# A change to a kernel

A Trainium2 kernel in Tile for eight cores. Each change is traced through the code before it is run; then its result is given, and at the end why.

## The inputs

From the reference program:

~~~python
kernel_name = 'mk_adaln_d2_jaxref_r8_fe2360'
~~~

The reference program's inputs, by name, type and shape, before any split over the cores:

~~~text
L0_attn_x: bfloat16 [8, 512, 128]
L0_attn_w_qkv: bfloat16 [384, 128]
L0_attn_w_proj: bfloat16 [128, 128]
L0_attn_b_proj: bfloat16 [128]
L0_ffn_gamma: bfloat16 [128]
L0_ffn_beta: bfloat16 [128]
L0_ffn_Wg: bfloat16 [8, 128]
L0_ffn_W1: bfloat16 [8, 128, 512]
L0_ffn_b1: bfloat16 [8, 512]
L0_ffn_W2: bfloat16 [8, 512, 128]
L0_ffn_b2: bfloat16 [8, 128]
L0_c: bfloat16 [8, 128]
L0_wmod: bfloat16 [128, 768]
L1_attn_Wq: bfloat16 [128, 128]
L1_attn_bq: bfloat16 [128]
L1_attn_Wk: bfloat16 [128, 128]
L1_attn_bk: bfloat16 [128]
L1_attn_Wv: bfloat16 [128, 1024]
L1_attn_bv: bfloat16 [1024]
L1_attn_gamma: bfloat16 [128]
L1_attn_beta: bfloat16 [128]
L1_ffn_gate_w: bfloat16 [8, 128]
L1_ffn_expert_w: bfloat16 [8, 128, 128]
L1_c: bfloat16 [8, 128]
L1_wmod: bfloat16 [128, 768]
~~~

## The kernel

This version passes the check below.

~~~python
import contextlib
import concourse.tile as tile
from concourse import mybir
import concourse.bass as bass
F32 = mybir.dt.float32
BF = mybir.dt.bfloat16
U32 = mybir.dt.uint32
I32 = mybir.dt.int32
A = mybir.AluOpType
AF = mybir.ActivationFunctionType
ET = mybir.EngineType
X = mybir.AxisListType.X
R8 = ("core_a", "core_b", "hbm")
PIECES = ((0, 1), (2,), (3,))
BOUND = 40.0
def input_shard_spec():
    return {
        "L0_attn_x": (R8, None, None),
        "L0_c": (R8, None),
        "L1_c": (R8, None),
    }
def kernel(tc, ins, outs):
    nc = tc.nc
    V, S, G, T, Y = nc.vector, nc.scalar, nc.gpsimd, nc.tensor, nc.sync
    with contextlib.ExitStack() as st:
        sp = st.enter_context(tc.sbuf_pool(name="sb", bufs=1))
        hp = st.enter_context(tc.sbuf_pool(name="hid", bufs=6))
        tp = st.enter_context(tc.sbuf_pool(name="tail", bufs=3))
        prp = st.enter_context(tc.sbuf_pool(name="pr", bufs=2))
        pp = st.enter_context(tc.psum_pool(name="ps", bufs=1))
        def sb(shape, dt, name):
            return sp.tile(shape, dt, name=name)
        def psb(dt=F32):
            return pp.tile([128, 512], dt, name="b1", tag="b1", bufs=2)
        def psy(shape=(128, 512), dt=F32):
            return pp.tile(list(shape), dt, name="y1", tag="y", bufs=2)
        def psu(shape=(128, 1024), dt=F32):
            return pp.tile(list(shape), dt, name="u1", tag="up", bufs=2)
        ms = st.enter_context(contextlib.ExitStack())
        ms.enter_context(tc.manual_schedule(engines={ET.PE, ET.DVE, ET.Activation, ET.Pool}))
        xt = sb([128, 4, 128], BF, "xt")
        cc_ = sb([128, 2], BF, "cc_")
        wmod = sb([128, 2, 768], BF, "wmod")
        wqkv = sb([128, 3, 128], BF, "wqkv")
        wpr = sb([128, 128], BF, "wpr")
        W1 = sb([128, 8, 512], BF, "W1")
        W2 = sb([128, 8, 4, 128], BF, "W2")
        rows = sb([8, 2, 128], BF, "rows")
        b1r = sb([128, 4096], BF, "b1r")
        b2r = sb([8, 128], BF, "b2r")
        colb = sb([128, 6], BF, "colb")
        bqv = sb([128, 1152], BF, "bqv")
        wq = sb([128, 2, 128], BF, "wq")
        wv = sb([128, 1024], BF, "wv")
        ew = sb([128, 8, 128], BF, "ew")
        def col(i, n):
            Y.dma_start(out=colb[:, i:i + 1], in_=ins[n].rearrange("(d a) -> d a", a=1))
        V.memset(b1r[:], 0.0)
        V.memset(bqv[:], 0.0)
        S.dma_start(out=xt[:], in_=ins["L0_attn_x"][0].rearrange("(c p) d -> p c d", p=128))
        Y.dma_start(out=cc_[:, 0:1], in_=ins["L0_c"].rearrange("a d -> d a"))
        Y.dma_start(out=wmod[:, 0, :], in_=ins["L0_wmod"][:, :])
        col(0, "L0_ffn_gamma")
        col(1, "L0_ffn_beta")
        S.dma_start(out=wqkv[:], in_=ins["L0_attn_w_qkv"].rearrange("(j p) d -> p j d", p=128))
        Y.dma_start(out=cc_[:, 1:2], in_=ins["L1_c"].rearrange("a d -> d a"))
        Y.dma_start(out=wmod[:, 1, :], in_=ins["L1_wmod"][:, :])
        S.dma_start(out=wpr[:], in_=ins["L0_attn_w_proj"][:, :])
        col(4, "L0_attn_b_proj")
        S.dma_start(out=W1[:, 0:4], in_=ins["L0_ffn_W1"][0:4].rearrange("e d f -> d e f"))
        Y.dma_start(out=b1r[0:1, :], in_=ins["L0_ffn_b1"].rearrange("(a e) f -> a (e f)", a=1))
        col(2, "L1_attn_gamma")
        col(3, "L1_attn_beta")
        Y.dma_start(out=W1[:, 4:8], in_=ins["L0_ffn_W1"][4:8].rearrange("e d f -> d e f"))
        Y.dma_start(out=rows[:, 0, :], in_=ins["L0_ffn_Wg"][:, :])
        Y.dma_start(out=wq[:, 0, :], in_=ins["L1_attn_Wq"][:, :])
        Y.dma_start(out=wq[:, 1, :], in_=ins["L1_attn_Wk"][:, :])
        Y.dma_start(out=bqv[0:1, 0:128], in_=ins["L1_attn_bq"].rearrange("(a d) -> a d", a=1))
        Y.dma_start(out=bqv[0:1, 128:1152], in_=ins["L1_attn_bv"].rearrange("(a d) -> a d", a=1))
        Y.dma_start(out=W2[:, 0:4], in_=ins["L0_ffn_W2"][0:4].rearrange("e (k p) d -> p e k d", p=128))
        Y.dma_start(out=wv[:], in_=ins["L1_attn_Wv"][:, :])
        Y.dma_start(out=b2r[:], in_=ins["L0_ffn_b2"][:, :])
        Y.dma_start(out=W2[:, 4:8], in_=ins["L0_ffn_W2"][4:8].rearrange("e (k p) d -> p e k d", p=128))
        Y.dma_start(out=ew[:], in_=ins["L1_ffn_expert_w"].rearrange("e f h -> f e h"))
        Y.dma_start(out=rows[:, 1, :], in_=ins["L1_ffn_gate_w"][:, :])
        S.preload_act_table_set("natural_log_exp_and_others")
        ident = sb([128, 128], BF, "ident")
        mask = sb([128, 128], BF, "mask")
        e127 = sb([128, 1], F32, "e127")
        eps = sb([128, 2], F32, "eps")
        mhalf = sb([128, 2], F32, "mhalf")
        mone = sb([128, 1], F32, "mone")
        L127 = sb([128, 128], BF, "L127")
        onesb = sb([128, 128], BF, "onesb")
        rowc = sb([128, 1], F32, "rowc")
        iota8 = sb([128, 8], U32, "iota8")
        hsel = sb([128, 2, 8], BF, "hsel")
        n0 = sb([128, 4, 128], BF, "n0")
        n1 = sb([128, 4, 128], BF, "n1")
        va = sb([128, 4, 129], BF, "va")
        vp = sb([128, 4, 8, 17], BF, "vp")
        wqp = sb([128, 2, 8, 32], BF, "wqp")
        ind = sb([128, 34], BF, "ind")
        x3n = [sb([128, 128], BF, "x3n%d" % c) for c in range(4)]
        V.memset(ident[:], 0.0)
        V.memset(mask[:], 1.0)
        V.memset(e127[:], 0.0)
        V.memset(eps[:, 0:1], 1e-5)
        V.memset(eps[:, 1:2], 1e-6)
        V.memset(mhalf[:], -0.5)
        V.memset(mone[:], -1.0)
        V.memset(L127[:], 0.0)
        V.memset(L127[:, 127:128], 1.0)
        V.memset(onesb[:], 1.0)
        V.memset(rowc[:], 0.0)
        V.memset(hsel[:], 1.0)
        V.memset(n0[:, :, 127:128], 1.0)
        V.memset(n1[:, :, 127:128], 1.0)
        V.memset(va[:, :, 128:129], 1.0)
        V.memset(vp[:, :, :, 16:17], 1.0)
        V.memset(wqp[:], 0.0)
        V.memset(ind[:], 0.0)
        for c in range(4):
            V.memset(x3n[c][:, 127:128], 1.0)
        def pool_consts():
            G.iota(iota8[:], pattern=[[1, 8]], base=0, channel_multiplier=0)
            mk3 = mask[:].rearrange("p (b e) -> p b e", e=8)
            G.affine_select(out=mk3, in_=mk3, pattern=[[-8, 16], [0, 8]], compare_op=A.is_ge, fill=0.0, base=0, channel_multiplier=1)
            G.affine_select(out=mk3, in_=mk3, pattern=[[8, 16], [0, 8]], compare_op=A.is_ge, fill=0.0, base=7, channel_multiplier=-1)
            G.affine_select(out=hsel[:], in_=hsel[:], pattern=[[128, 2], [-32, 8]], compare_op=A.is_ge, fill=0.0, base=0, channel_multiplier=1)
            G.affine_select(out=hsel[:], in_=hsel[:], pattern=[[-128, 2], [32, 8]], compare_op=A.is_ge, fill=0.0, base=15, channel_multiplier=-1)
            for j in range(4):
                G.affine_select(out=rowc[:], in_=rowc[:], pattern=[[0, 1]], compare_op=A.not_equal, fill=1.0, base=-32 * j - 16, channel_multiplier=1)
            G.affine_select(out=wqp[:, 1, :, 16:17], in_=wqp[:, 1, :, 16:17], pattern=[[0, 8], [0, 1]], compare_op=A.not_equal, fill=1.0, base=-127, channel_multiplier=1)
        G.affine_select(out=ident[:], in_=ident[:], pattern=[[-1, 128]], compare_op=A.not_equal, fill=1.0, base=0, channel_multiplier=1)
        G.affine_select(out=e127[:], in_=e127[:], pattern=[[0, 1]], compare_op=A.not_equal, fill=1.0, base=-127, channel_multiplier=1)
        silh = sb([128, 2, 2], BF, "silh")
        mod = [sb([128, 6], F32, "mod%d" % l) for l in range(2)]
        modp = [sb([128, 2], F32, "modp%d" % l) for l in range(2)]
        gg = [sb([128, 2], F32, "gg%d" % l) for l in range(2)]
        rb = [sb([128, 3, 128], F32, "rb%d" % l) for l in range(2)]
        ENG = (V, G)
        sc = [sb([128, 2], F32, "sc%d" % l) for l in range(2)]
        def mod_exp(l):
            ENG[l].tensor_scalar(out=sc[l][:, 0:1], in0=cc_[:, l:l + 1], scalar1=-80.0, scalar2=None, op0=A.max)
            S.activation(out=sc[l][:, 1:2], in_=sc[l][:, 0:1], func=AF.Exp, scale=-1.0)
        def mod_silu(l):
            E = ENG[l]
            sd = sb([128, 2], F32, "sd%d" % l)
            E.tensor_scalar(out=sd[:, 0:1], in0=sc[l][:, 1:2], scalar1=1.0, scalar2=None, op0=A.add)
            sil = sb([128, 1], F32, "sil%d" % l)
            if l == 0:
                V.reciprocal(out=sd[:, 1:2], in_=sd[:, 0:1])
            else:
                G.tensor_tensor(out=sd[:, 1:2], in0=sd[:, 0:1], in1=mone[:], op=A.pow)
            E.tensor_tensor(out=sil[:], in0=sd[:, 1:2], in1=cc_[:, l:l + 1], op=A.mult)
            E.tensor_copy(out=silh[:, l, 0:1], in_=sil[:])
            E.tensor_tensor(out=silh[:, l, 1:2], in0=sil[:], in1=silh[:, l, 0:1], op=A.subtract)
        def mod_mm(l):
            mp = pp.tile([128, 6, 2], F32, name="y1", tag="y", bufs=2)
            for j in range(6):
                T.matmul(mp[:, j, :], lhsT=wmod[:, l, j * 128:(j + 1) * 128], rhs=silh[:, l, :], start=True, stop=True)
            return mp
        def mod_sum(l, mp):
            if l == 0:
                V.tensor_reduce(out=mod[l][:], in_=mp[:], axis=X, op=A.add)
            else:
                mps = sb([128, 6, 2], F32, "mps")
                S.copy(out=mps[:], in_=mp[:])
                G.tensor_tensor(out=mod[l][:], in0=mps[:, :, 0], in1=mps[:, :, 1], op=A.add)
            ENG[l].tensor_scalar(out=modp[l][:], in0=mod[l][:, 1::3], scalar1=1.0, scalar2=None, op0=A.add)
        mb = [sb([128, 2, 3], BF, "mb%d" % l) for l in range(2)]
        def mod_gates(l):
            for _ in mod_gates_(l):
                pass
        def mod_gates_(l):
            E = ENG[l]
            sg = sb([128, 2], F32, "sg%d" % l)
            E.tensor_scalar(out=sg[:], in0=mod[l][:, 2::3], scalar1=0.0, scalar2=2.0, op0=A.is_ge, op1=A.mult)
            cols = sb([128, 3], F32, "cols%d" % l)
            E.tensor_copy(out=cols[:, 0:1], in_=modp[l][:, 1 - l:2 - l])
            E.tensor_scalar(out=sg[:], in0=sg[:], scalar1=-1.0, scalar2=None, op0=A.add)
            if l == 0:
                yield
            mg = sb([128, 2], F32, "mg%d" % l)
            c0 = 4 - 3 * l
            E.tensor_copy(out=cols[:, 1:2], in_=mod[l][:, c0 - 1:c0])
            E.tensor_tensor(out=mg[:], in0=sg[:], in1=mod[l][:, 2::3], op=A.mult)
            E.tensor_scalar(out=mg[:], in0=mg[:], scalar1=0.25, scalar2=None, op0=A.max)
            E.tensor_tensor(out=gg[l][:], in0=sg[:], in1=mg[:], op=A.mult)
            E.tensor_copy(out=cols[:, 2:3], in_=gg[l][:, 1 - l:2 - l])
            E.tensor_copy(out=mb[l][:, 0, :], in_=cols[:])
            E.tensor_tensor(out=mb[l][:, 1, :], in0=cols[:], in1=mb[l][:, 0, :], op=A.subtract)
        def mod_rows(l):
            pr = psb()
            for i in range(3):
                for k in range(2):
                    T.matmul(pr[:, i * 128:(i + 1) * 128], lhsT=mb[l][:, k, i:i + 1].to_broadcast([128, 128]), rhs=ident[:], start=(k == 0), stop=(k == 1))
            return pr
        def rows_out(l, pr):
            S.copy(out=rb[l][:].rearrange("p a b -> p (a b)"), in_=pr[:, 0:384])
        def fold_matrix(i, nm, E):
            gc = sb([128, 2], F32, nm + "g")
            E.tensor_copy(out=gc[:, 0:1], in_=colb[:, i:i + 1])
            E.tensor_tensor(out=gc[:, 1:2], in0=gc[:, 0:1], in1=e127[:], op=A.mult)
            m = sb([128, 128], BF, nm)
            E.tensor_scalar(out=m[:], in0=ident[:], scalar1=gc[:, 0:1], scalar2=gc[:, 1:2], op0=A.mult, op1=A.subtract)
            E.tensor_copy(out=m[:, 127:128], in_=colb[:, i + 1:i + 2])
            return m
        def bn(src, cs, nm):
            s6 = sb([128, len(cs), 6], F32, nm + "s")
            for i, c in enumerate(cs):
                V.bn_stats(out=s6[:, i, :], in_=src(c))
            return s6
        def aggr(s6, nm):
            mv = sb([128, s6.shape[1], 2], F32, nm + "m")
            for i in range(s6.shape[1]):
                V.bn_aggr(out=mv[:, i, :], in_=s6[:, i, :])
            return mv
        def rstd(mv, n, nm, pool=False):
            r = sb([128, n], F32, nm + "r")
            v = sb([128, n], F32, nm + "v")
            if pool:
                V.tensor_scalar(out=v[:], in0=mv[:, :, 1], scalar1=1e-5, scalar2=None, op0=A.add)
                G.tensor_tensor(out=r[:], in0=v[:], in1=mhalf[:, 0:n], op=A.pow)
            else:
                S.activation(out=v[:], in_=mv[:, :, 1], func=AF.Ln, bias=eps[:, 0:1])
                S.activation(out=r[:], in_=v[:], func=AF.Exp, scale=-0.5)
            return r
        class adaln:
            def __init__(self, xv, l, cs, nm, h, n, pool):
                self.xv, self.l, self.cs, self.nm, self.h, self.n, self.pool = xv, l, cs, nm, h, n, pool
            def bn1(self):
                self.s = bn(self.xv, self.cs, self.nm + "a")
            def r1(self):
                self.mv = aggr(self.s, self.nm + "a")
                self.r = rstd(self.mv, len(self.cs), self.nm + "a", self.pool)
            def t1(self):
                self.t = sb([128, len(self.cs), 128], F32, self.nm + "t")
                for i, c in enumerate(self.cs):
                    V.scalar_tensor_tensor(out=self.t[:, i, :], in0=self.xv(c), scalar=self.mv[:, i, 0:1], in1=rb[self.l][:, 0, :], op0=A.subtract, op1=A.mult)
            def h1(self):
                for i, c in enumerate(self.cs):
                    V.scalar_tensor_tensor(out=self.h[:, c, :], in0=self.t[:, i, :], scalar=self.r[:, i:i + 1], in1=rb[self.l][:, 1, :], op0=A.mult, op1=A.add)
            def bn2(self):
                self.s2 = bn(lambda c: self.h[:, c, :], self.cs, self.nm + "b")
            def r2(self):
                self.mv2 = aggr(self.s2, self.nm + "b")
                self.rr = rstd(self.mv2, len(self.cs), self.nm + "b", self.pool)
            def n1(self):
                for i, c in enumerate(self.cs):
                    V.tensor_scalar(out=self.n[:, c, 0:127], in0=self.h[:, c, 0:127], scalar1=self.mv2[:, i, 0:1], scalar2=self.rr[:, i:i + 1], op0=A.subtract, op1=A.mult)
            def s1(self):
                self.bn1()
                self.r1()
                self.t1()
            def s2_(self):
                self.h1()
                self.bn2()
                self.r2()
        def toT(src, cs):
            p = psb(BF)
            for i, c in enumerate(cs):
                T.transpose(out=p[:, i * 128:(i + 1) * 128], in_=src[:, c, :], identity=ident[:])
            return p
        def toT_out(dst, p, cs):
            V.tensor_copy(out=dst[:, cs[0] * 128:(cs[-1] + 1) * 128], in_=p[:, 0:128 * len(cs)])
        ALL = range(4)
        M0 = fold_matrix(0, "M0", G)
        pool_consts()
        W1f = sb([128, 8, 512], BF, "W1f")
        def fold_half(e, i, p):
            if i == 0:
                T.matmul(p[:], lhsT=M0[:], rhs=W1[:, e, :], start=True, stop=False)
            else:
                T.matmul(p[:], lhsT=L127[:], rhs=b1r[:, e * 512:(e + 1) * 512], start=False, stop=True)
        def fold_W1(e):
            p = psy()
            for i in range(2):
                fold_half(e, i, p)
            return p
        def fold_out(e, p):
            S.copy(out=W1f[:, e, :], in_=p[:])
        def fold(e):
            fold_out(e, fold_W1(e))
        mod_exp(0)
        s6 = bn(lambda c: xt[:, c, :], ALL, "l0")
        mv = aggr(s6, "l0")
        r = rstd(mv, 4, "l0")
        mod_silu(0)
        wT = sb([128, 3, 128], BF, "wT")
        pw = psb(BF)
        for j in (1, 0, 2):
            T.transpose(out=pw[:, j * 128:(j + 1) * 128], in_=wqkv[:, j, :], identity=ident[:])
        S.copy(out=wT[:].rearrange("p a b -> p (a b)"), in_=pw[:, 0:384])
        mp0 = mod_mm(0)
        xh = sb([128, 4, 128], BF, "xh")
        hT = sb([128, 512], BF, "hT")
        pt = psb(BF)
        def hT_out(hf):
            V.tensor_scalar(out=hT[:, hf * 256:hf * 256 + 256], in0=pt[:, hf * 256:hf * 256 + 256], scalar1=modp[0][:, 0:1], scalar2=mod[0][:, 0:1], op0=A.mult, op1=A.add)
        g0 = mod_gates_(0)
        for c in ALL:
            V.tensor_scalar(out=xh[:, c, :], in0=xt[:, c, :], scalar1=mv[:, c, 0:1], scalar2=r[:, c:c + 1], op0=A.subtract, op1=A.mult)
            T.transpose(out=pt[:, c * 128:(c + 1) * 128], in_=xh[:, c, :], identity=ident[:])
            if c == 1:
                mod_sum(0, mp0)
                p0 = psy()
                fold_half(0, 0, p0)
        fold_half(0, 1, p0)
        next(g0)
        hT_out(0)
        hT_out(1)
        mod_exp(1)
        mod_silu(1)
        pk = psu((128, 512))
        pq = psu((128, 512))
        pv = psb()
        ke = sb([128, 2, 512], BF, "ke")
        km = sb([128, 2, 512], BF, "km")
        kf = sb([128, 512], BF, "kf")
        qf = sb([128, 512], BF, "qf")
        for c in ALL:
            T.matmul(pk[:, c * 128:(c + 1) * 128], lhsT=hT[:, c * 128:(c + 1) * 128], rhs=wT[:, 1, :], start=True, stop=True)
        S.activation(out=ke[:, 0, :], in_=pk[:], func=AF.Exp)
        T.matmul(pq[:], lhsT=wT[:, 0, :], rhs=hT[:], start=True, stop=True)
        S.activation(out=ke[:, 1, :], in_=pq[:], func=AF.Exp)
        for c in ALL:
            T.matmul(pv[:, c * 128:(c + 1) * 128], lhsT=hT[:, c * 128:(c + 1) * 128], rhs=wT[:, 2, :], start=True, stop=True)
        for _ in g0:
            pass
        def elu(i, ps, dst):
            V.tensor_scalar(out=km[:, i, :], in0=ke[:, i, :], scalar1=1.0, scalar2=None, op0=A.min)
            V.scalar_tensor_tensor(out=dst[:], in0=ps[:], scalar=0.0, in1=km[:, i, :], op0=A.max, op1=A.add)
        elu(0, pk, kf)
        S.copy(out=va[:, :, 0:128], in_=pv[:].rearrange("p (c d) -> p c d", c=4))
        fold_out(0, p0)
        elu(1, pq, qf)
        pkv = psb()
        for c in ALL:
            T.matmul(pkv[:, 0:129], lhsT=kf[:, c * 128:(c + 1) * 128], rhs=va[:, c, :], start=(c == 0), stop=(c == 3))
        mp1 = mod_mm(1)
        mod_sum(1, mp1)
        p1 = fold_W1(1)
        fold_out(1, p1)
        kvs = sb([128, 2, 128], BF, "kvs")
        ks = sb([128, 1], F32, "ks")
        V.tensor_copy(out=ks[:], in_=pkv[:, 128:129])
        V.tensor_scalar(out=kvs[:, 1, :], in0=mask[:], scalar1=ks[:], scalar2=None, op0=A.mult)
        V.tensor_tensor(out=kvs[:, 0, :], in0=pkv[:, 0:128], in1=mask[:], op=A.mult)
        pden = psu((128, 512))
        pnum = psu((128, 2, 512))
        T.matmul(pden[:], lhsT=kvs[:, 1, :], rhs=qf[:], start=True, stop=True)
        T.matmul(pnum[:, 0, 0:256], lhsT=kvs[:, 0, :], rhs=qf[:, 0:256], start=True, stop=True)
        wps = sb([128, 128], BF, "wps")
        V.tensor_scalar(out=wps[:], in0=wpr[:], scalar1=gg[0][:, 0:1], scalar2=None, op0=A.mult)
        bpc = sb([128, 1], F32, "bpc")
        V.tensor_tensor(out=bpc[:], in0=gg[0][:, 0:1], in1=colb[:, 4:5], op=A.mult)
        pwp = psb(BF)
        T.transpose(out=pwp[:, 0:128], in_=wps[:], identity=ident[:])
        T.matmul(pnum[:, 1, 0:256], lhsT=kvs[:, 0, :], rhs=qf[:, 256:512], start=True, stop=True)
        pr0 = mod_rows(0)
        bpd = sb([128, 128], BF, "bpd")
        V.tensor_scalar(out=bpd[:], in0=ident[:], scalar1=bpc[:], scalar2=None, op0=A.mult)
        wpT = sb([128, 128], BF, "wpT")
        V.tensor_copy(out=wpT[:], in_=pwp[:, 0:128])
        z1 = sb([128, 512], F32, "z1")
        zh = [sb([128, 256], F32, "zh%d" % i) for i in range(2)]
        oT = [sb([128, 256], BF, "oT%d" % i) for i in range(2)]
        x1 = sb([128, 4, 128], F32, "x1")
        def divide(hf):
            sl = slice(hf * 256, hf * 256 + 256)
            S.activation(out=z1[:, sl], in_=pden[:, sl], func=AF.Ln, bias=eps[:, 1:2])
            S.activation(out=zh[hf][:], in_=z1[:, sl], func=AF.Exp, scale=-1.0)
        def divided(hf):
            V.tensor_tensor(out=oT[hf][:], in0=pnum[:, hf, 0:256], in1=zh[hf][:], op=A.mult)
        px = [None, None]
        def proj(hf):
            px[hf] = psb()
            for i in range(2):
                T.matmul(px[hf][:, i * 128:(i + 1) * 128], lhsT=onesb[:], rhs=bpd[:], start=(i == 0), stop=False, skip_group_check=True)
            for i in range(2):
                T.matmul(px[hf][:, i * 128:(i + 1) * 128], lhsT=oT[hf][:, i * 128:(i + 1) * 128], rhs=wpT[:], start=False, stop=(i == 1), skip_group_check=True)
        def proj_out(hf):
            V.tensor_tensor(out=x1[:, 2 * hf:2 * hf + 2, :], in0=px[hf][:, 0:256].rearrange("p (c d) -> p c d", c=2), in1=xt[:, 2 * hf:2 * hf + 2, :], op=A.add)
        divide(0)
        divided(0)
        divide(1)
        proj(0)
        p2 = fold_W1(2)
        rows_out(0, pr0)
        fold_out(2, p2)
        proj_out(0)
        mod_gates(1)
        M1 = fold_matrix(2, "M1", G)
        acc = [sb([128, 128], F32, "acc%d" % c) for c in ALL]
        hg = sb([128, 4, 128], F32, "hg")
        h0 = sb([128, 4, 128], F32, "h0")
        h1 = sb([128, 4, 128], F32, "h1")
        def scaleW2(e):
            G.tensor_tensor(out=W2[:, e], in0=W2[:, e], in1=rb[0][:, 2, :].unsqueeze(1).to_broadcast([128, 4, 128]), op=A.mult)
        def acc_init(a):
            G.tensor_tensor(out=hg[:, a:a + 2, :], in0=h0[:, a:a + 2, :], in1=rb[0][:, 2, :].unsqueeze(1).to_broadcast([128, 2, 128]), op=A.mult)
            for c in (a, a + 1):
                G.tensor_tensor(out=acc[c][:], in0=hg[:, c, :], in1=x1[:, c, :], op=A.add)
        wvf = sb([128, 128], BF, "wvf")
        def qkv_weights():
            pwq = psy()
            T.matmul(pwq[:, 0:256], lhsT=M1[:], rhs=wq[:].rearrange("p a b -> p (a b)"), start=True, stop=True)
            T.matmul(pwq[:, 0:128], lhsT=L127[:], rhs=bqv[:, 0:128], start=False, stop=True, skip_group_check=True)
            wv8 = wv[:].rearrange("p (a b) -> p b a", b=8)
            bv8 = bqv[:, 128:1152].rearrange("p (a b) -> p b a", b=8)
            for i in range(8):
                T.matmul(pwq[:, 256:384], lhsT=M1[:], rhs=wv8[:, i, :], start=(i == 0), stop=False, skip_group_check=True)
                T.matmul(pwq[:, 256:384], lhsT=L127[:], rhs=bv8[:, i, :], start=False, stop=(i == 7), skip_group_check=True)
            return pwq
        def qkv_weights_out(pwq):
            S.activation(out=wqp[:, :, :, 0:16], in_=pwq[:, 0:256].rearrange("p (w h k) -> p w h k", w=2, h=8), func=AF.Copy, scale=0.5)
            S.copy(out=wvf[:], in_=pwq[:, 256:384])
        xnT = sb([128, 512], BF, "xnT")
        nT = sb([128, 512], BF, "nT")
        x1v = lambda c: x1[:, c, :]
        FA = adaln(x1v, 0, (0, 1), "f0", h0, n0, False)
        FB = adaln(x1v, 0, (2, 3), "f1", h0, n0, True)
        FB_s = sb([128, 2, 6], F32, "f1as")
        FA.bn1()
        FA.r1()
        divided(1)
        proj(1)
        p3 = fold_W1(3)
        FA.t1()
        fold_out(3, p3)
        FA.h1()
        scaleW2(0)
        scaleW2(1)
        acc_init(0)
        p4 = fold_W1(4)
        fold_out(4, p4)
        pgw = psb(BF)
        T.transpose(out=pgw[:, 0:8], in_=rows[:, 0, :], identity=ident[0:8, 0:8])
        WgR = sb([128, 8], BF, "WgR")
        WgT = sb([128, 8], BF, "WgT")
        S.copy(out=WgR[:], in_=pgw[:, 0:8])
        FA.bn2()
        FA.r2()
        S.preload_act_table_set("gelu_apprx_tanh_and_others")
        pgw = psb()
        T.matmul(pgw[:, 0:8], lhsT=M0[:], rhs=WgR[:], start=True, stop=True)
        pwq = qkv_weights()
        p5 = fold_W1(5)
        proj_out(1)
        V.bn_stats(out=FB_s[:, 0, :], in_=x1[:, 2, :])
        FA.n1()
        pA = toT(n0, (0, 1))
        V.bn_stats(out=FB_s[:, 1, :], in_=x1[:, 3, :])
        toT_out(xnT, pA, (0, 1))
        V.tensor_copy(out=WgT[:], in_=pgw[:, 0:8])
        FB.s = FB_s
        FB.r1()
        qkv_weights_out(pwq)
        fold_out(5, p5)
        hid = {}
        py = {}
        gts = sb([128, 4, 8], F32, "gts")
        gtb = sb([128, 4, 8], BF, "gtb")
        def up(k, e):
            t = hp.tile([128, 8, 128], BF, name="hidt")
            p = psu((128, 8, 128))
            if k == 0:
                for q in range(4):
                    T.matmul(p[:, 2 * q:2 * q + 2, :].rearrange("p a b -> p (a b)"), lhsT=W1f[:, e, q * 128:(q + 1) * 128], rhs=xnT[:, 0:256], start=True, stop=True)
            else:
                for q in range(8):
                    T.matmul(p[:, q, :], lhsT=W1f[:, 2 * e + q // 4, (q % 4) * 128:(q % 4) * 128 + 128], rhs=xnT[:, (k + 1) * 128:(k + 2) * 128], start=True, stop=True)
            S.activation(out=t[:], in_=p[:], func=AF.Gelu_apprx_tanh)
            hid[k, e] = t
        def dmm(k, e):
            t = hid[k, e]
            p = py[k, e] = psy((128, 2, 128))
            for i in range(2):
                for q in range(4):
                    if k == 0:
                        T.matmul(p[:, i, :], lhsT=t[:, 2 * q + i, :], rhs=W2[:, e, q, :], start=(q == 0), stop=(q == 3))
                    else:
                        T.matmul(p[:, i, :], lhsT=t[:, 4 * i + q, :], rhs=W2[:, 2 * e + i, q, :], start=(q == 0), stop=(q == 3))
        def dacc(k, e):
            p = py[k, e]
            for i in range(2):
                c, x = (i, e) if k == 0 else (k + 1, 2 * e + i)
                V.scalar_tensor_tensor(out=acc[c][:], in0=p[:, i, :], scalar=gts[:, c, x:x + 1], in1=acc[c][:], op0=A.mult, op1=A.add)
        def dacc1(k, e, i):
            c, x = k + 1, 2 * e + i
            V.scalar_tensor_tensor(out=acc[c][:], in0=py[k, e][:, i, :], scalar=gts[:, c, x:x + 1], in1=acc[c][:], op0=A.mult, op1=A.add)
        gT = sb([8, 512], BF, "gT")
        b2s = sb([8, 128], BF, "b2s")
        b2t = sb([128, 256], F32, "b2t")
        def b2_add(hf):
            pg = psb(BF)
            for i in range(2):
                T.transpose(out=pg[0:8, i * 128:(i + 1) * 128], in_=gtb[:, 2 * hf + i, :], identity=ident[:])
            S.copy(out=gT[:, hf * 256:hf * 256 + 256], in_=pg[0:8, 0:256])
            pb = psb()
            for i in range(2):
                c = 2 * hf + i
                T.matmul(pb[:, i * 128:(i + 1) * 128], lhsT=gT[:, c * 128:(c + 1) * 128], rhs=b2s[:], start=True, stop=True)
            if hf == 0:
                for c in range(2):
                    V.tensor_tensor(out=acc[c][:], in0=pb[:, c * 128:(c + 1) * 128], in1=acc[c][:], op=A.add)
            else:
                S.copy(out=b2t[:], in_=pb[:, 0:256])
                for c in (2, 3):
                    G.tensor_tensor(out=acc[c][:], in0=b2t[:, (c - 2) * 128:(c - 1) * 128], in1=acc[c][:], op=A.add)
        qq = sb([128, 2, 512], BF, "qq")
        kk = sb([128, 2, 512], BF, "kk")
        sqr = [sb([128, 2, 512], BF, "sqr%d" % w) for w in range(2)]
        qsh = sb([128, 1], F32, "qsh")
        pqk = {}
        def qk_mm(k):
            cs = PIECES[k]
            n = 128 * len(cs)
            for w in (1, 0):
                p = pqk[k, w] = psb()
                for g in range(2):
                    T.matmul(p[:, g * n:(g + 1) * n], lhsT=wqp[:, w, 4 * g:4 * g + 4, :].rearrange("p a b -> p (a b)"), rhs=nT[:, cs[0] * 128:cs[0] * 128 + n], start=True, stop=True)
        def v_mm(k):
            cs = PIECES[k]
            n = 128 * len(cs)
            pv = psb()
            for i, c in enumerate(cs):
                T.matmul(pv[:, i * 128:(i + 1) * 128], lhsT=nT[:, c * 128:(c + 1) * 128], rhs=wvf[:], start=True, stop=True)
            return pv
        def v_out(k, pv):
            cs = PIECES[k]
            out, in_ = vp[:, cs[0]:cs[-1] + 1, :, 0:16], pv[:, 0:128 * len(cs)].rearrange("p (c h k) -> p c h k", c=len(cs), h=8)
            if k == 0:
                S.copy(out=out, in_=in_)
            else:
                V.tensor_copy(out=out, in_=in_)
        def sq_first(w):
            p = pqk[0, w][:].rearrange("p (g s) -> p g s", g=2)
            S.activation(out=sqr[w][:, :, 0:256], in_=p, func=AF.Square)
        nrm = sb([8, 2], F32, "nrm")
        def norm_mm(w):
            pn = psu((8, 256))
            for g in range(2):
                T.matmul(pn[:], lhsT=hsel[:, g, :], rhs=sqr[w][:, g, 0:256], start=(g == 0), stop=(g == 1))
            return pn
        def norm_max(w, pn):
            V.tensor_reduce(out=nrm[:, w:w + 1], in_=pn[:], axis=X, op=A.max)
        def qk_later(k):
            sl = slice(PIECES[k][0] * 128, PIECES[k][0] * 128 + 128)
            V.tensor_copy(out=kk[:, :, sl], in_=pqk[k, 1][:, 0:256].rearrange("p (g s) -> p g s", g=2))
            shifted_q(k, pqk[k, 0])
        def sq_later(k):
            lo = PIECES[k][0]
            sl = slice(lo * 128, lo * 128 + 128)
            V.tensor_tensor(out=sqr[1][:, :, sl], in0=kk[:, :, sl], in1=kk[:, :, sl], op=A.mult)
            q = qq[:].rearrange("p g (b a) -> p g b a", b=8)[:, :, :, 16 * lo:16 * lo + 16]
            V.tensor_tensor(out=sqr[0][:, :, sl].rearrange("p g (b a) -> p g b a", b=8), in0=q, in1=q, op=A.mult)
        def norm_later(k):
            sl = slice(PIECES[k][0] * 128, PIECES[k][0] * 128 + 128)
            pn = pp.tile([128, 2, 8], F32, name="y1", tag="y", bufs=2)
            for w in range(2):
                for g in range(2):
                    T.matmul(pn[:, w, :], lhsT=sqr[w][:, g, sl], rhs=hsel[:, g, :], start=(g == 0), stop=(g == 1))
            V.tensor_scalar(out=ind[:, 16 * k - 14:16 * k + 2], in0=pn[:].rearrange("p a b -> p (a b)"), scalar1=BOUND, scalar2=None, op0=A.is_gt)
        def shifted_q(k, p, gs=(0, 2)):
            lo, m = 16 * PIECES[k][0], 16 * len(PIECES[k])
            V.tensor_scalar(out=qq[:, gs[0]:gs[1]].rearrange("p g (b a) -> p g b a", b=8)[:, :, :, lo:lo + m], in0=p[:, gs[0] * 8 * m:gs[1] * 8 * m].rearrange("p (g a b) -> p g b a", g=gs[1] - gs[0], b=8), scalar1=qsh[:], scalar2=None, op0=A.add)
        def shift():
            nb = sb([8, 1], BF, "nb")
            V.tensor_scalar(out=nb[:], in0=nrm[:, 0:1], scalar1=nrm[:, 1:2], scalar2=0.51, op0=A.add, op1=A.mult)
            pb = psu((128, 8))
            T.matmul(pb[:], lhsT=nb[:].to_broadcast([8, 128]), rhs=ident[0:8, 0:8], start=True, stop=True)
            yield
            ngm = sb([128, 1], F32, "ngm")
            V.tensor_reduce(out=ngm[:], in_=pb[:], axis=X, op=A.max, negate=True)
            yield
            V.tensor_tensor(out=qsh[:], in0=ngm[:], in1=rowc[:], op=A.mult)
            yield
            V.tensor_scalar(out=ind[0:8, 0:2], in0=nrm[:], scalar1=BOUND, scalar2=None, op0=A.is_gt)
        P = [sb([128, 4, 8, 2, 64], BF, "P%d" % c) for c in ALL]
        def probs(c, ts, lo, hi):
            g = c // 2
            n = hi - lo
            ps = psu((128, 2, 512))
            for k, t in enumerate(ts):
                for i in range(2):
                    j = 32 * ((2 * c + i) % 4)
                    T.matmul(ps[:, i, k * 8 * n:(k + 1) * 8 * n], lhsT=kk[j:j + 32, g, t * 128:(t + 1) * 128], rhs=qq[j:j + 32, g, :].rearrange("p (b a) -> p b a", b=8)[:, :, lo:hi], start=True, stop=True, tile_position=(j, 0))
            src = ps[:, :, 0:len(ts) * 8 * n].rearrange("p i (b a) -> p i b a", a=n)
            dst = P[c][:, ts[0]:ts[-1] + 1].rearrange("p t b i a -> p i (t b) a")[:, :, :, lo:hi]
            S.activation(out=dst, in_=src, func=AF.Exp)
        def later_probs(c):
            probs(c, (0, 1), 32, 48)
            probs(c, (2,), 0, 48)
        def flag(n, engines):
            p = psb()
            T.matmul(p[0:1, 0:n], lhsT=onesb[:, 0:1], rhs=ind[:, 0:n], start=True, stop=True)
            fl = sb([1, 1], I32, "fl%d" % n)
            V.tensor_reduce(out=fl[:], in_=p[0:1, 0:n], axis=X, op=A.max)
            return fl
        class router:
            def __init__(self, cs):
                self.cs = cs
                self.lo, self.n = cs[0], len(cs)
            def tile(self, nm, shape=None, dt=F32):
                return sb([128] + (shape or [self.n, 8]), dt, "%s%d" % (nm, self.lo))
            def mm(self):
                self.pl = psb()
                for i, c in enumerate(self.cs):
                    T.matmul(self.pl[:, i * 8:i * 8 + 8], lhsT=xnT[:, c * 128:(c + 1) * 128], rhs=WgT[:], start=True, stop=True)
            def top(self):
                n = self.n
                self.m8, self.i8 = self.tile("m8"), self.tile("i8", None, U32)
                for i in range(n):
                    V.max(out=self.m8[:, i, :], in_=self.pl[:, i * 8:i * 8 + 8])
                    yield
                self.m8d = self.tile("m8d")
                V.tensor_tensor(out=self.m8d[:], in0=self.m8[:], in1=self.m8[:, :, 0:1].to_broadcast([128, n, 8]), op=A.subtract)
                yield
                for i in range(n):
                    V.max_index(out=self.i8[:, i, :], in_max=self.m8[:, i, :], in_values=self.pl[:, i * 8:i * 8 + 8])
                    yield
                self.oh = [self.tile("oh%d_" % k) for k in range(2)]
                for k in range(2):
                    V.tensor_tensor(out=self.oh[k][:], in0=iota8[:].unsqueeze(1).to_broadcast([128, n, 8]), in1=self.i8[:, :, k:k + 1].to_broadcast([128, n, 8]), op=A.is_equal)
                    yield
            def tanh(self):
                self.th = self.tile("th")
                S.activation(out=self.th[:], in_=self.m8d[:], func=AF.Tanh, scale=0.5)
            def gates(self):
                n, lo = self.n, self.lo
                td, ex, zz, dn, g12 = self.tile("td"), self.tile("ex"), self.tile("zz", [n]), self.tile("dn", [n]), self.tile("g12", [n, 2])
                V.tensor_scalar(out=td[:], in0=self.th[:], scalar1=-1.0, scalar2=1.0, op0=A.mult, op1=A.add)
                yield
                V.reciprocal(out=td[:], in_=td[:])
                yield
                V.scalar_tensor_tensor(out=ex[:], in0=self.th[:], scalar=1.0, in1=td[:], op0=A.add, op1=A.mult)
                yield
                V.tensor_reduce(out=zz[:], in_=ex[:], axis=X, op=A.add)
                yield
                V.tensor_tensor(out=dn[:], in0=ex[:, :, 0], in1=ex[:, :, 1], op=A.add)
                yield
                V.scalar_tensor_tensor(out=dn[:], in0=zz[:], scalar=1e-9, in1=dn[:], op0=A.mult, op1=A.add)
                yield
                V.reciprocal(out=dn[:], in_=dn[:])
                yield
                V.tensor_tensor(out=g12[:], in0=ex[:, :, 0:2], in1=dn[:].unsqueeze(2).to_broadcast([128, n, 2]), op=A.mult)
                yield
                ga = [self.tile("ga%d_" % k) for k in range(2)]
                for k in range(2):
                    V.tensor_tensor(out=ga[k][:], in0=self.oh[k][:], in1=g12[:, :, k:k + 1].to_broadcast([128, n, 8]), op=A.mult)
                    yield
                V.tensor_tensor(out=gts[:, lo:lo + n, :], in0=ga[0][:], in1=ga[1][:], op=A.add)
                yield
        M1b = sb([128, 128], BF, "M1b")
        mbe = sb([128, 1], F32, "mbe")
        dgb = sb([128, 128], BF, "dgb")
        ews = sb([128, 8, 128], BF, "ews")
        def expert_weights():
            G.tensor_tensor(out=mbe[:], in0=modp[1][:, 1:2], in1=e127[:], op=A.mult)
            G.tensor_scalar(out=M1b[:], in0=ident[:], scalar1=modp[1][:, 1:2], scalar2=mbe[:], op0=A.mult, op1=A.subtract)
            G.tensor_copy(out=M1b[:, 127:128], in_=mod[1][:, 3:4])
            G.tensor_scalar(out=dgb[:], in0=ident[:], scalar1=gg[1][:, 1:2], scalar2=None, op0=A.mult)
        def expert_scale(hh):
            G.tensor_tensor(out=ews[:, hh * 4:hh * 4 + 4, :].rearrange("p a b -> p (a b)"), in0=ew[:, hh * 4:hh * 4 + 4, :].rearrange("p a b -> p (a b)"), in1=gg[1][:, 1:2].to_broadcast([128, 512]), op=A.mult)
        pgt_ = {}
        def gate_bf(hf):
            S.copy(out=gtb[:, 2 * hf:2 * hf + 2, :], in_=gts[:, 2 * hf:2 * hf + 2, :])
        def b2_T(hf):
            pg = psb(BF)
            for i in range(2):
                T.transpose(out=pg[0:8, i * 128:(i + 1) * 128], in_=gtb[:, 2 * hf + i, :], identity=ident[:])
            S.copy(out=gT[:, hf * 256:hf * 256 + 256], in_=pg[0:8, 0:256])
        def b2_mm(hf):
            pb = psb()
            for i in range(2):
                c = 2 * hf + i
                T.matmul(pb[:, i * 128:(i + 1) * 128], lhsT=gT[:, c * 128:(c + 1) * 128], rhs=b2s[:], start=True, stop=True)
            for i in range(2):
                c = 2 * hf + i
                V.tensor_tensor(out=acc[c][:], in0=pb[:, i * 128:(i + 1) * 128], in1=acc[c][:], op=A.add)
        x2v = lambda c: acc[c][:]
        L = [adaln(x2v, 1, PIECES[k], "g%d" % k, h1, n1, True) for k in range(3)]
        RA, RB = router((0, 1)), router((2, 3))
        def dn(k, e):
            dmm(k, e)
            dacc(k, e)
        ewT = sb([128, 8, 128], BF, "ewT")
        ewf = sb([128, 8, 128], BF, "ewf")
        gwR = sb([128, 8], BF, "gwR")
        gwT = sb([128, 8], BF, "gwT")
        def experts_T():
            p = psu((128, 8, 128), BF)
            for e in range(8):
                T.transpose(out=p[:, e, :], in_=ews[:, e, :], identity=ident[:])
            return p
        def experts_fold(hh):
            p = psy()
            T.matmul(p[:], lhsT=M1b[:], rhs=ewT[:, hh * 4:hh * 4 + 4, :].rearrange("p a b -> p (a b)"), start=True, stop=False)
            T.matmul(p[:], lhsT=M1b[:], rhs=dgb[:].unsqueeze(1).to_broadcast([128, 4, 128]), start=False, stop=True)
            return p
        def experts_out(hh, p):
            S.copy(out=ewf[:, hh * 4:hh * 4 + 4, :].rearrange("p a b -> p (a b)"), in_=p[:])
        def gate_weights():
            p = psy((128, 8), BF)
            T.transpose(out=p[:], in_=rows[:, 1, :], identity=ident[0:8, 0:8])
            V.tensor_copy(out=gwR[:], in_=p[:])
        def gate_fold():
            p = psy((128, 8))
            T.matmul(p[:], lhsT=M1b[:], rhs=gwR[:], start=True, stop=True)
            V.tensor_copy(out=gwT[:], in_=p[:])
        def run(g, n=99):
            for _ in range(n):
                if next(g, "end") == "end":
                    break
        up(0, 0)
        RA.mm()
        p6 = fold_W1(6)
        ra = RA.top()
        run(ra, 3)
        FB.t1()
        run(ra)
        scaleW2(2)
        fold_out(6, p6)
        RA.tanh()
        up(0, 1)
        p7 = fold_W1(7)
        ra = RA.gates()
        run(ra, 3)
        FB.h1()
        run(ra, 3)
        FB.bn2()
        run(ra, 2)
        FB.r2()
        run(ra)
        scaleW2(3)
        up(0, 2)
        fold_out(7, p7)
        pr1 = mod_rows(1)
        scaleW2(4)
        G.tensor_tensor(out=b2s[:], in0=b2r[:], in1=rb[0][0:8, 2, :], op=A.mult)
        up(0, 3)
        rows_out(1, pr1)
        dn(0, 0)
        FB.n1()
        up(0, 4)
        gate_bf(0)
        dn(0, 1)
        scaleW2(5)
        scaleW2(6)
        acc_init(2)
        scaleW2(7)
        up(0, 5)
        pB = toT(n0, (2, 3))
        toT_out(xnT, pB, (2, 3))
        dn(0, 2)
        expert_weights()
        up(0, 6)
        RB.mm()
        rt = RB.top()
        run(rt, 3)
        dmm(0, 3)
        b2_T(0)
        dacc(0, 3)
        run(rt)
        up(0, 7)
        RB.tanh()
        dn(0, 4)
        b2_mm(0)
        rg = RB.gates()
        run(rg, 4)
        up(1, 0)
        dn(0, 5)
        run(rg, 4)
        up(1, 1)
        dn(0, 6)
        run(rg)
        up(1, 2)
        gate_bf(1)
        dn(0, 7)
        L[0].s1()
        up(1, 3)
        dn(1, 0)
        b2_T(1)
        expert_scale(0)
        L[0].h1()
        L[0].bn2()
        L[0].r2()
        up(2, 0)
        dn(1, 1)
        expert_scale(1)
        up(2, 1)
        L[0].n1()
        b2_mm(1)
        up(2, 2)
        dmm(1, 2)
        up(2, 3)
        p = toT(n1, PIECES[0])
        toT_out(nT, p, PIECES[0])
        dacc(1, 2)
        dn(1, 3)
        qk_mm(0)
        L[1].s1()
        dmm(2, 0)
        sq_first(1)
        sq_first(0)
        pn = norm_mm(1)
        norm_max(1, pn)
        pn = norm_mm(0)
        dacc1(2, 0, 0)
        norm_max(0, pn)
        dmm(2, 1)
        sh = shift()
        run(sh, 1)
        dacc1(2, 0, 1)
        pe = experts_T()
        S.preload_act_table_set("natural_log_exp_and_others")
        S.copy(out=kk[:, :, 0:256], in_=pqk[0, 1][:].rearrange("p (g s) -> p g s", g=2))
        run(sh, 1)
        dmm(2, 2)
        L[1].h1()
        S.copy(out=ewT[:].rearrange("p a b -> p (a b)"), in_=pe[:].rearrange("p a b -> p (a b)"))
        run(sh, 1)
        shifted_q(0, pqk[0, 0], (0, 1))
        L[1].bn2()
        L[1].r2()
        probs(0, (0, 1), 0, 32)
        dacc(2, 1)
        probs(1, (0, 1), 0, 32)
        dmm(2, 3)
        dacc1(2, 2, 0)
        shifted_q(0, pqk[0, 0], (1, 2))
        dacc1(2, 2, 1)
        L[1].n1()
        dacc(2, 3)
        probs(2, (0, 1), 0, 32)
        p = toT(n1, PIECES[1])
        probs(3, (0, 1), 0, 32)
        toT_out(nT, p, PIECES[1])
        L[2].s1()
        run(sh)
        qk_mm(1)
        pf0 = experts_fold(0)
        qk_later(1)
        L[2].h1()
        L[2].bn2()
        L[2].r2()
        experts_out(0, pf0)
        later_probs(0)
        pv = v_mm(0)
        gate_weights()
        L[2].n1()
        p = toT(n1, PIECES[2])
        toT_out(nT, p, PIECES[2])
        v_out(0, pv)
        sq_later(1)
        later_probs(1)
        pf1 = experts_fold(1)
        qk_mm(2)
        qk_later(2)
        sq_later(2)
        experts_out(1, pf1)
        later_probs(2)
        gate_fold()
        norm_later(1)
        norm_later(2)
        pv = v_mm(1)
        v_out(1, pv)
        later_probs(3)
        fl = flag(34, None)
        pv = v_mm(2)
        v_out(2, pv)
        def last_a(c):
            probs(c, (0, 1, 2), 48, 64)
        def last_b(c):
            probs(c, (3,), 0, 64)
        last_a(0)
        last_b(0)
        ms.close()
        rv = nc.values_load(fl[:], engines=[ET.PE, ET.DVE, ET.Activation], min_val=0, max_val=128)
        with tc.If(rv != 0):
            for g in range(2):
                for b in range(4):
                    bs = slice(b * 128, b * 128 + 128)
                    mp4 = prp.tile([128, 4, 32], BF, name="mp4")
                    V.memset(mp4[:], 0.0)
                    for i in range(4):
                        ps = psy()
                        T.matmul(ps[:], lhsT=qq[32 * i:32 * i + 32, g, bs], rhs=kk[32 * i:32 * i + 32, g, :], start=True, stop=True, tile_position=(32 * i, 0))
                        V.tensor_reduce(out=mp4[:, i, 16:17], in_=ps[:], axis=X, op=A.max, negate=True)
                    pm = psy()
                    T.matmul(pm[:, 0:128], lhsT=mp4[:].rearrange("p a b -> p (a b)"), rhs=ident[:], start=True, stop=True)
                    V.tensor_tensor(out=qq[:, g, bs], in0=pm[:, 0:128], in1=qq[:, g, bs], op=A.add)
            for c in ALL:
                for i in range(2):
                    j = 32 * ((2 * c + i) % 4)
                    for t in (ALL if c == 0 else range(3)):
                        n = 64 if c == 0 else 48
                        ps = psy()
                        T.matmul(ps[:, 0:8 * n], lhsT=kk[j:j + 32, c // 2, t * 128:(t + 1) * 128], rhs=qq[j:j + 32, c // 2, :].rearrange("p (b a) -> p b a", b=8)[:, :, 0:n], start=True, stop=True, tile_position=(j, 0))
                        S.activation(out=P[c][:, t, :, i, 0:n], in_=ps[:, 0:8 * n].rearrange("p (b a) -> p b a", a=n), func=AF.Exp)
        mt = st.enter_context(contextlib.ExitStack())
        mt.enter_context(tc.manual_schedule(engines={ET.PE, ET.DVE, ET.Activation, ET.Pool}))
        res = [sb([128, 128], BF, "res%d" % c) for c in ALL]
        every = [sb([128, 8, 128], BF, "every%d" % c) for c in ALL]
        class chunk:
            def __init__(self, c):
                self.c = c
            def av(self, ts):
                c = self.c
                if ts[0] == 0:
                    self.pob = psb() if c < 2 else psy()
                    self.po = self.pob[:, 0:272].rearrange("p (a i b) -> p a i b", a=8, i=2)
                for t in ts:
                    for sr in range(8):
                        T.matmul(self.po[:, sr].rearrange("p i b -> p (i b)"), lhsT=P[c][:, t, sr].rearrange("p i a -> p (i a)"), rhs=vp[:, t, 2 * c:2 * c + 2, :].rearrange("p a b -> p (a b)"), start=(t == 0 and sr == 0), stop=(t == 3 and sr == 7), skip_group_check=True)
            def att(self):
                rc = tp.tile([128, 8], F32, name="rc")
                V.reciprocal(out=rc[:], in_=self.po[:, :, 0, 16])
                at = tp.tile([128, 128], F32, name="at")
                for i in range(2):
                    q = slice(64 * i, 64 * i + 64)
                    V.tensor_tensor(out=at[q].rearrange("p (a b) -> p a b", a=8), in0=self.po[q, :, i, 0:16], in1=rc[q].unsqueeze(2).to_broadcast([64, 8, 16]), op=A.mult)
                self.ag = tp.tile([128, 128], F32, name="ag")
                (G if self.c < 3 else V).tensor_tensor(out=self.ag[:], in0=at[:], in1=rb[1][:, 2, :], op=A.mult)
            def add(self):
                nm = "o%d" % self.c
                self.x3 = tp.tile([128, 128], F32, name="x3")
                V.tensor_tensor(out=self.x3[:], in0=self.ag[:], in1=acc[self.c][:], op=A.add)
                self.mv = aggr(bn(lambda c: self.x3[:], (self.c,), nm), nm)
            def ln(self):
                self.r = rstd(self.mv, 1, "o%d" % self.c)
            def norm(self):
                c = self.c
                V.tensor_scalar(out=x3n[c][:, 0:127], in0=self.x3[:, 0:127], scalar1=self.mv[:, 0, 0:1], scalar2=self.r[:], op0=A.subtract, op1=A.mult)
                T.matmul(self.pob[:, 384:512], lhsT=x3n[c][:], rhs=ident[:], start=True, stop=True, skip_group_check=True)
            def gate(self):
                xT = tp.tile([128, 128], BF, name="xT")
                V.tensor_copy(out=xT[:], in_=self.pob[:, 384:512])
                T.matmul(self.pob[:, 320:328], lhsT=xT[:], rhs=gwT[:], start=True, stop=True, skip_group_check=True)
                self.py = []
                for i in range(2):
                    p = psu((128, 512)) if self.c < 3 else psb()
                    T.matmul(p[:], lhsT=xT[:], rhs=ewf[:, 4 * i:4 * i + 4, :].rearrange("p a b -> p (a b)"), start=True, stop=True)
                    self.py.append(p)
            def pick(self):
                pgt = self.pob[:, 320:328]
                gm = tp.tile([128, 8], F32, name="gm")
                V.max(out=gm[:], in_=pgt)
                gi = tp.tile([128, 8], U32, name="gi")
                V.max_index(out=gi[:], in_max=gm[:], in_values=pgt)
                self.oh = tp.tile([128, 8], F32, name="oh")
                V.tensor_tensor(out=self.oh[:], in0=iota8[:], in1=gi[:, 0:1].to_broadcast([128, 8]), op=A.is_equal)
                self.sy = tp.tile([128, 8, 128], BF, name="sy")
                V.tensor_tensor(out=self.sy[:, 0:4, :], in0=self.py[0][:].rearrange("p (e d) -> p e d", e=4), in1=self.oh[:, 0:4].unsqueeze(2).to_broadcast([128, 4, 128]), op=A.mult)
            def pick_act(self):
                for e in range(4, 8):
                    S.activation(out=self.sy[:, e, :], in_=self.py[1][:, (e - 4) * 128:(e - 3) * 128], func=AF.Copy, scale=self.oh[:, e:e + 1])
                for e in range(8):
                    T.matmul(self.pob[:, 0:128], lhsT=ident[:], rhs=self.sy[:, e, :], start=(e == 0), stop=(e == 7), skip_group_check=True)
            def out(self):
                V.tensor_tensor(out=res[self.c][:], in0=self.pob[:, 0:128], in1=self.x3[:], op=A.add)
        C = [chunk(c) for c in ALL]
        last_a(1)
        C[0].av(ALL)
        last_b(1)
        C[0].att()
        last_a(2)
        last_b(2)
        C[1].av(ALL)
        C[0].add()
        C[0].ln()
        C[1].att()
        last_a(3)
        last_b(3)
        C[2].av(ALL)
        C[0].norm()
        C[0].gate()
        C[1].add()
        C[1].ln()
        C[3].av(ALL)
        C[2].att()
        C[1].norm()
        C[0].pick()
        C[0].pick_act()
        C[1].gate()
        C[2].add()
        C[2].ln()
        C[3].att()
        C[0].out()
        C[2].norm()
        C[3].add()
        C[3].ln()
        C[1].pick()
        C[1].pick_act()
        C[3].norm()
        C[2].gate()
        C[1].out()
        C[3].gate()
        C[2].pick()
        C[2].pick_act()
        C[3].pick()
        C[3].pick_act()
        C[2].out()
        C[3].out()
        mt.close()
        with tc.collective(replica_groups=[list(range(8))], shared_outs=[e[:] for e in every], sems=4) as cc:
            for c in ALL:
                cc.remote_dma_broadcast_einops(every[c][:], res[c][:], remote_sem=cc.sems[c], repeat="R p f -> S p R f")
                cc.wait_inc(cc.sems[c], 16, acquire=[every[c][:]])
                Y.dma_start(out=outs[0][:, c * 128:(c + 1) * 128, :].rearrange("r p d -> p r d"), in_=every[c][:])
~~~

## The check

Each version is built for the chip and then run in the instruction-level simulator with its race detector on. The run must end, and the outputs must be finite and agree with the reference within bounds. A version can fail by a data race, a semaphore race, a deadlock, NaN or inf, wrong values, a read of memory that it has not written, or a refusal by the build. The simulator fills memory that was never written with NaN and refuses most reads of bytes that still belong to an earlier tile. Tile gives a tile its slot at its first write; tiles of one tag take their slots in the order in which the code first writes them, while other ready work may be reordered; a deadlock over slots is found when the kernel is built.

## Change 1, to the kernel above

~~~diff
--- before.py
+++ after.py
@@ -936,9 +936,9 @@
                 c = self.c
                 V.tensor_scalar(out=x3n[c][:, 0:127], in0=self.x3[:, 0:127], scalar1=self.mv[:, 0, 0:1], scalar2=self.r[:], op0=A.subtract, op1=A.mult)
                 T.matmul(self.pob[:, 384:512], lhsT=x3n[c][:], rhs=ident[:], start=True, stop=True, skip_group_check=True)
-            def gate(self):
+            def gate(self, cp):
                 xT = tp.tile([128, 128], BF, name="xT")
-                V.tensor_copy(out=xT[:], in_=self.pob[:, 384:512])
+                cp(out=xT[:], in_=self.pob[:, 384:512])
                 T.matmul(self.pob[:, 320:328], lhsT=xT[:], rhs=gwT[:], start=True, stop=True, skip_group_check=True)
                 self.py = []
                 for i in range(2):
@@ -964,41 +964,41 @@
                 V.tensor_tensor(out=res[self.c][:], in0=self.pob[:, 0:128], in1=self.x3[:], op=A.add)
         C = [chunk(c) for c in ALL]
         last_a(1)
+        last_b(1)
         C[0].av(ALL)
-        last_b(1)
-        C[0].att()
         last_a(2)
         last_b(2)
+        C[0].att()
         C[1].av(ALL)
         C[0].add()
         C[0].ln()
-        C[1].att()
         last_a(3)
         last_b(3)
+        C[1].att()
         C[2].av(ALL)
         C[0].norm()
-        C[0].gate()
+        C[0].gate(V.tensor_copy)
         C[1].add()
         C[1].ln()
-        C[3].av(ALL)
         C[2].att()
         C[1].norm()
+        C[3].av(ALL)
+        C[1].gate(S.copy)
+        C[2].add()
+        C[2].ln()
         C[0].pick()
         C[0].pick_act()
-        C[1].gate()
-        C[2].add()
-        C[2].ln()
         C[3].att()
-        C[0].out()
         C[2].norm()
         C[3].add()
         C[3].ln()
         C[1].pick()
         C[1].pick_act()
+        C[2].gate(S.copy)
+        C[0].out()
         C[3].norm()
-        C[2].gate()
+        C[3].gate(S.copy)
         C[1].out()
-        C[3].gate()
         C[2].pick()
         C[2].pick_act()
         C[3].pick()
~~~

### Trace

1. Hunks, in order:
 - `gate(self, cp)` takes a copy function; `cp(out=xT[:], in_=self.pob[:, 384:512])` touches the `xT` tag and the `pob` bank. C[0] uses `V.tensor_copy`, the others `S.copy`.
 - `last_b(1)` moves before `C[0].av`, and `C[0].att`, `C[1].att` move below later `last_a`/`last_b` pairs: `up` slots, ACT and PE order.
 - `C[3].av` moves below `C[1].norm`: a `y` slot.
 - `C[1].gate`, `C[2].add` and `C[2].ln` move above `C[0].pick`: `up`, `x3`.
 - `C[0].out` moves from before `C[2].norm` to after `C[2].gate`: `x3`, `pob`, `res0`.
 - `C[3].gate` moves above `C[1].out`: `b1` slots.

2. Is `S.copy` legal on these operands? It reads fp32 PSUM and writes bf16 SBUF. The Trainium skill's PSUM page lets ScalarE read PSUM at an element-aligned address; column 384 is byte 1536. The ScalarE page puts copy in every table set, so no set is missing. The source is written by the `norm` matmul `T.matmul(self.pob[:, 384:512], ...)`, which is earlier in the text for each chunk. This closes.

3. Do the probability moves starve the `up` tag? Each `last_a` or `last_b` takes one of two slots, and its Exp is the slot's only reader. With `last_b(1)` ahead of `C[0].av`, PE waits only for Exps already issued to ACT. `C[0].av` reads `P[0]`, and `C[1].av` reads `P[1]`, both written before. Closed by `S.activation(out=dst, in_=src, func=AF.Exp)` following each matmul group.

4. Can `C[1].gate` obtain `up` slots while `C[0].py` holds both? Its first matmul needs `py[0]` of chunk 0 freed by the DVE multiply in `C[0].pick`, and its second needs `py[1]` freed by four ACT copies in `C[0].pick_act`. Both lie later in the text, on other engines than PE. DVE before that runs `C[2].add`, fed by `C[2].att`, whose `po` came from the earlier `C[2].av`. ACT before it runs the chunk 1 copy, fed by the earlier `norm` matmul, and `C[2].ln`. Neither DVE nor ACT needs PE work behind `C[1].gate`, so no cycle here.

5. The same question for `C[3].gate`: its `psb()` pair takes the `b1` slots of chunks 0 and 1. Chunk 0's is freed by `C[0].out`, already above. Chunk 1's is freed by `C[1].out`, textually after, on DVE; it needs `C[1].pick_act` matmuls, earlier on PE. With `S.copy`, chunk 3's gate puts nothing on DVE. PE waits, then proceeds.

6. Rotating `tail` tiles come next: `tp = st.enter_context(tc.sbuf_pool(name="tail", bufs=3))`, and four chunks each create one `x3`. `self.x3 = tp.tile([128, 128], F32, name="x3")` is first written by `V.tensor_tensor(out=self.x3[:], ...)` in `add`. Chunks 0, 1, 2 fill slots 0, 1, 2; chunk 3 needs chunk 0's slot. Who last reads chunk 0's `x3`? `out`: `V.tensor_tensor(out=res[self.c][:], in0=self.pob[:, 0:128], in1=self.x3[:], op=A.add)`.

7. Text order before the change: `C[0].out()`, `C[2].norm()`, `C[3].add()`; the slot was free. After: `C[3].att()`, `C[2].norm()`, `C[3].add()`, `C[3].ln()`, `C[1].pick()`, `C[1].pick_act()`, `C[2].gate(S.copy)`, `C[0].out()`. Both the new writer and the last reader are DVE instructions. Could DVE take `C[0].out` first? The section is opened by `tc.manual_schedule(engines={ET.PE, ET.DVE, ET.Activation, ET.Pool})`, which names DVE, so its written order stands. `C[3].add` waits for a release depending on `C[0].out`, which stands behind it on the same queue. The cycle has no exit.

8. Other three-deep tags: `rc`, `at`, `ag` of chunk 0 end in `att` or `add`, before chunk 3's `att`. `xT` of chunk 0 ends in its own gate; `gm`, `gi` end in `C[0].pick` and `oh`, `sy` in `C[0].pick_act`, before `C[3].pick`. Only `x3` lives until `out`.

9. `C[3].av` writes a `y` bank, the second beside chunk 2's; `gate_fold` and `norm_later` tiles were read earlier. No further fault.

10. Step 7 is decisive and does not depend on timing: four `x3` tiles are live over three slots, with the freeing read queued behind the fourth write. The builder should report a slot deadlock before any simulation. The remaining doubt is whether `manual_schedule` fixes DVE order as its engine list indicates.

Verdict before the run: it deadlocks (chance of passing: 4 in 100).

### Result

The version deadlocked.

~~~text
concourse.bass_interp.DeadlockException: Deadlock detected!
Tile x3_1778 (needed by I-1779, InstTensorTensor from kernel.py::931) is waiting for a slot of tag 'x3' (without tag= or offset=, a tile's tag is its name) of pool 'tail' (bufs=3); all of that tag's slots are held by x3_1609, x3_1680, x3_1739.
If the tiles on a line above must be live at the same time, raise bufs= for their tag or give some of them another tag.
Core 0, ins I-1781, InstBNStats from kernel.py::213 deadlocked waiting for instruction I-1779, InstTensorTensor from kernel.py::931 to complete in instruction I-1781
Core 0, ins I-1783, InstBNStatsAggregate from kernel.py::218 deadlocked waiting for instruction I-1781, InstBNStats from kernel.py::213 to complete in instruction I-1783
Core 0, ins I-1786, InstActivation from kernel.py::227 deadlocked waiting for instruction I-1783, InstBNStatsAggregate from kernel.py::218 to complete in instruction I-1786
Core 0, ins I-1787, InstActivation from kernel.py::228 deadlocked waiting for instruction I-1786, InstActivation from kernel.py::227 to complete in instruction I-1787
Core 0, ins I-1789, InstMax from kernel.py::951 deadlocked waiting for instruction I-1783, InstBNStatsAggregate from kernel.py::218 to start in instruction I-1789
Core 0, ins I-1791, InstMaxIndex from kernel.py::953 deadlocked waiting for instruction I-1789, InstMax from kernel.py::951 to complete in instruction I-1791
Core 0, ins I-1793, InstTensorTensor from kernel.py::955 deadlocked waiting for instruction I-1791, InstMaxIndex from kernel.py::953 to complete in instruction I-1793
Core 0, ins I-1795, InstTensorTensor from kernel.py::957 deadlocked waiting for instruction I-1793, InstTensorTensor from kernel.py::955 to complete in instruction I-1795
Core 0, ins I-1796, InstActivation from kernel.py::960 deadlocked waiting for instruction I-1793, InstTensorTensor from kernel.py::955 to complete in instruction I-1796
Core 0, ins I-1796, InstActivation from kernels/kernel
~~~

## Trying a fix

Steps 6 and 7 found this fault: I-1779 at line 931 is the write in C[3].add, and x3_1609, x3_1680, x3_1739 are the tiles of chunks 0, 1, 2. A fourth x3 slot keeps the late C[0].out, which moving it back would undo.

~~~diff
--- before.py
+++ after.py
@@ -928,5 +928,5 @@
             def add(self):
                 nm = "o%d" % self.c
-                self.x3 = tp.tile([128, 128], F32, name="x3")
+                self.x3 = tp.tile([128, 128], F32, name="x3", tag="x3", bufs=4)
                 V.tensor_tensor(out=self.x3[:], in0=self.ag[:], in1=acc[self.c][:], op=A.add)
                 self.mv = aggr(bn(lambda c: self.x3[:], (self.c,), nm), nm)
~~~

Four chunks write four x3 tiles, so none waits for a release. The added slot costs 512 bytes per partition on roughly 172 KiB counted, below about 208 KiB. C[3].gate still waits for C[1].out, whose matmuls stand earlier on PE; that wait, which the first deadlock kept out of view, has an exit. The per-tag bufs= form is used here only on PSUM tiles, a small doubt. Chance of passing: 90 in 100.

The patched version passed the check.

The pass confirms that four `x3` slots suffice with the late `C[0].out`, that the tile-level `bufs=4` works in an SBUF pool, and that the waits of `C[3].gate` resolve. It shows that the tiles fit, not the exact space total; the patched version was not run on a chip. The patch cures the fault for the check and keeps the whole change, for 512 bytes per partition.

## Why change 1 failed

Tile's slot rule decides the case: a tile's first write waits for the release of the slot's former tile, and that release depends on all of the former tile's accessors. When every slot of the tag is held and each holder's release is queued behind the waiting write on one hand-ordered engine, no release ever comes. Before the change, `C[0].out()` stood ahead of `C[3].add()` on DVE, which protected three slots for four chunks.

On a chip. The build stops while the instructions are being ordered, so no program exists and nothing reaches a chip.

The trace in hindsight. Steps 6 and 7 decided it, and both hold. Step 10's doubt, whether `manual_schedule` fixes the DVE order, is settled: the build stopped at the write that step 7 named.

Step 8 holds: chunk 0's other `tail` tiles are last read before chunk 3's are first written, and the patched version passes with those tags still three deep. Steps 4 and 5 found no cycle over `up` or `b1`, and step 9 none over `y`; the patched version keeps that order and passes.

To carry over. When a reader is moved later past another chunk's first write on a hand-ordered engine, count the live tiles of each tag against `bufs` at that write, and look for the releasing read behind it on the same queue, or behind other work that needs that write.
